# A change to a kernel

A Trainium2 kernel in Tile. Each change is traced through the code before it is run; then its result is given, and at the end why.

## The inputs

From the reference program:

~~~python
kernel_name = 'mk_sandwich_d1_jaxref_r4_d6f964'
~~~

The reference program's inputs, by name, type and shape:

~~~text
L0_attn_x: float32 [4, 1024, 256]
L0_attn_ln1_g: float32 [256]
L0_attn_ln1_b: float32 [256]
L0_attn_wq: float32 [256, 256]
L0_attn_wk: float32 [256, 256]
L0_attn_wv: float32 [256, 256]
L0_attn_wo: float32 [256, 256]
L0_attn_bo: float32 [256]
L0_attn_ln2_g: float32 [256]
L0_attn_ln2_b: float32 [256]
L0_attn_w_ff1: float32 [256, 1024]
L0_attn_b_ff1: float32 [1024]
L0_attn_w_ff2: float32 [1024, 256]
L0_attn_b_ff2: float32 [256]
L0_attn_w_d: float32 [256, 256]
L0_attn_b_d: float32 [256]
L0_ffn_norm_w: float32 [256]
L0_ffn_w1: float32 [1024, 256]
L0_ffn_w3: float32 [1024, 256]
L0_ffn_w2: float32 [256, 1024]
L0_ffn_gate_w: float32 [8, 256]
L0_ffn_a1: float32 [8, 16, 256]
L0_ffn_b1: float32 [8, 1024, 16]
L0_ffn_a3: float32 [8, 16, 256]
L0_ffn_b3: float32 [8, 1024, 16]
L0_ffn_a2: float32 [8, 16, 1024]
L0_ffn_b2: float32 [8, 256, 16]
~~~

## The kernel

This version passes the check below.

~~~python
from contextlib import ExitStack
import concourse.bass as bass
import concourse.tile as tile
from concourse import mybir
from concourse.masks import make_identity
from concourse._compat import with_exitstack
F32 = mybir.dt.float32
U32 = mybir.dt.uint32
AF = mybir.ActivationFunctionType
ALU = mybir.AluOpType
AX = mybir.AxisListType
P = 128
D = 256
DC = D // P
HEADS, DH = 4, 64
FF = 1024
FC = FF // P
E, R = 8, 16
SCALING = 2.0
QK_SCALE = DH ** -0.25
NB, NTOK = 4, 1024
TB = 4
BLK = TB * P
BPB = NTOK // BLK
NBLK = NB * BPB
V_LN1G, V_LN1B, V_LN2G, V_LN2B, V_BFF2, V_NORM, V_BFF1 = 0, 2, 4, 6, 8, 10, 12
@with_exitstack
def sandwich_kernel(
    ctx: ExitStack,
    tc: tile.TileContext,
    x: bass.AP,
    vecs: bass.AP,
    wqv: bass.AP,
    wk: bass.AP,
    wo: bass.AP,
    bo: bass.AP,
    wff1: bass.AP,
    wff2: bass.AP,
    wd: bass.AP,
    bd: bass.AP,
    a13: bass.AP,
    gate: bass.AP,
    w1: bass.AP,
    w3: bass.AP,
    b1: bass.AP,
    b3: bass.AP,
    a2: bass.AP,
    w2: bass.AP,
    b2: bass.AP,
    out: bass.AP,
):
    nc = tc.nc
    PSUM = bass.MemoryType.PSUM
    wp = ctx.enter_context(tc.tile_pool(name="wp", bufs=1))
    sm = ctx.enter_context(tc.tile_pool(name="sm", bufs=2))
    xp = ctx.enter_context(tc.tile_pool(name="xp", bufs=4))
    bp = ctx.enter_context(tc.tile_pool(name="bp", bufs=1))
    big = ctx.enter_context(tc.tile_pool(name="big", bufs=2))
    qp = ctx.enter_context(tc.tile_pool(name="qp", bufs=2))
    mp1 = ctx.enter_context(tc.tile_pool(name="mp1", bufs=1))
    mp2 = ctx.enter_context(tc.tile_pool(name="mp2", bufs=2))
    ps = ctx.enter_context(tc.tile_pool(name="ps", bufs=2, space=PSUM))
    phh = ctx.enter_context(tc.tile_pool(name="phh", bufs=2, space=PSUM))
    pyy = ctx.enter_context(tc.tile_pool(name="pyy", bufs=1, space=PSUM))
    ident = wp.tile([P, P], F32, tag="ident", name="ident")
    make_identity(nc, ident)
    ones = wp.tile([P, P], F32, tag="ones", name="ones")
    nc.gpsimd.memset(ones, 1.0)
    neghalf = wp.tile([P, 2 * TB], F32, tag="neghalf", name="neghalf")
    nc.gpsimd.memset(neghalf, -0.5)
    eidx = wp.tile([P, E, R], F32, tag="eidx", name="eidx")
    for e in range(E):
        nc.gpsimd.memset(eidx[:, e, :], float(e))
    eidx_f = eidx.rearrange("p e r -> p (e r)")
    cbds = []
    for c in range(DC):
        t = wp.tile([P, P], F32, tag=f"cbd{c}", name=f"cbd{c}")
        nc.gpsimd.memset(t, 0.0)
        cbds.append(t)
    xts = {}
    def tokens(ap, i):
        return ap[i * BLK : (i + 1) * BLK, :].rearrange("(p t) d -> p t d", t=TB)
    def load_x(i):
        xt = xp.tile([P, TB, D], F32, tag="x", name=f"x_{i}")
        nc.sync.dma_start(out=xt, in_=tokens(x, i))
        xts[i] = xt
    def load_w(eng, src, shape, name, pattern=None, **kw):
        t = wp.tile(shape, F32, tag=name, name=name)
        eng.dma_start(out=t, in_=src.rearrange(pattern, **kw) if pattern else src)
        return t
    load_x(0)
    vec = load_w(nc.scalar, vecs, [P, 20], "vec")
    wqv_s = load_w(nc.scalar, wqv, [P, DC, 2 * D], "wqv_s", "(c p) f -> p c f", p=P)
    load_x(1)
    wk_s = load_w(nc.scalar, wk, [P, DC, D], "wk_s", "(c p) f -> p c f", p=P)
    wo_s = load_w(nc.scalar, wo, [P, DC, D], "wo_s", "(c p) f -> p c f", p=P)
    bo_s = load_w(nc.scalar, bo.partition_broadcast(P), [P, D], "bo_s")
    wff2_s = mp1.tile([P, FC, D], F32, tag="actA", name="wff2_s")
    nc.sync.dma_start(out=wff2_s, in_=wff2.rearrange("(c p) f -> p c f", p=P))
    wd_s = load_w(nc.sync, wd, [P, DC, D], "wd_s", "(c p) f -> p c f", p=P)
    bd_s = load_w(nc.sync, bd.partition_broadcast(P), [P, D], "bd_s")
    wff1_s = load_w(nc.sync, wff1, [P, DC, FF], "wff1_s", "(c p) f -> p c f", p=P)
    a13_s = load_w(nc.sync, a13, [P, DC, D], "a13_s", "(c p) f -> p c f", p=P)
    gate_s = load_w(nc.sync, gate, [P, DC, E], "gate_s", "(c p) f -> p c f", p=P)
    w1_s = load_w(nc.sync, w1, [P, DC, FF], "w1_s", "(c p) f -> p c f", p=P)
    b1_s = load_w(nc.sync, b1, [P, FF], "b1_s")
    w3_s = load_w(nc.sync, w3, [P, DC, FF], "w3_s", "(c p) f -> p c f", p=P)
    b3_s = load_w(nc.sync, b3, [P, FF], "b3_s")
    a2_s = load_w(nc.sync, a2, [P, FC, P], "a2_s", "(c p) f -> p c f", p=P)
    w2_s = load_w(nc.sync, w2, [P, FC, D], "w2_s", "(c p) f -> p c f", p=P)
    b2_s = load_w(nc.sync, b2, [P, D], "b2_s")
    def psum(name):
        return ps.tile([P, BLK], F32, tag="ps", name=name)
    def blk(shape, tag, name):
        return bp.tile(shape, F32, tag=tag, name=name)
    def small(shape, tag, name, bufs=None):
        return sm.tile(shape, F32, tag=tag, name=name, **({"bufs": bufs} if bufs else {}))
    pe = [0.0]
    def mm(out_, lhsT, rhs, start, stop, **kw):
        pe[0] += 4 * max(rhs.shape[-1], 64)
        nc.tensor.matmul(out_, lhsT=lhsT, rhs=rhs, start=start, stop=stop, **kw)
    def flip(out_, in_):
        pe[0] += 2 * P
        nc.tensor.transpose(out_, in_, ident)
    def vcol(v, c):
        return vec[:, v + c : v + c + 1]
    def stats(t, name, bufs=2):
        st = small([P, TB, 6], "st", f"st_{name}")
        mv = small([P, TB, 2], "mv" if bufs == 2 else "mvl", f"mv_{name}", bufs)
        for j in range(TB):
            nc.vector.bn_stats(out=st[:, j, :], in_=t[:, j, :])
            nc.vector.bn_aggr(out=mv[:, j, :], in_=st[:, j, :])
        return mv
    def rsqrt(mv, eps, name):
        a = small([P, TB], "rsa", f"rsa_{name}", 4)
        r = small([P, TB], "rs", f"rs_{name}", 4)
        nc.vector.tensor_scalar(a, mv[:, :, 1], eps, None, ALU.add)
        nc.gpsimd.tensor_tensor(r, a, neghalf[:, 0:TB], ALU.pow)
        return a, r
    def rsqrt2(mv, eps, eps2, name, tag):
        a = small([P, 2, TB], "r2a", f"r2a_{name}", 4)
        q = small([P, TB], "r2q", f"r2q_{name}", 4)
        r = small([P, 2, TB], tag, f"r2_{name}", 6)
        nc.vector.tensor_scalar(a[:, 0, :], mv[:, :, 1], eps, None, ALU.add)
        nc.vector.reciprocal(q, a[:, 0, :])
        nc.vector.tensor_tensor(q, q, mv[:, :, 1], ALU.mult)
        nc.vector.tensor_scalar(a[:, 1, :], q, eps2, None, ALU.add)
        nc.gpsimd.tensor_tensor(
            r.rearrange("p a t -> p (a t)"), a.rearrange("p a t -> p (a t)"), neghalf, ALU.pow
        )
        nc.vector.tensor_tensor(r[:, 1, :], r[:, 1, :], r[:, 0, :], ALU.mult)
        return r
    def normalize(dst, src, mv, r):
        for j in range(TB):
            nc.vector.tensor_scalar(
                dst[:, j, :], src[:, j, :], mv[:, j, 0:1], r[:, j : j + 1],
                ALU.subtract, ALU.mult,
            )
    def transposed(src, name, evacuate):
        for c in range(DC):
            pt = psum(f"pt_{name}_{c}")
            for j in range(TB):
                flip(pt[:, j * P : (j + 1) * P], src[:, j, c * P : (c + 1) * P])
            evacuate(c, pt)
            yield 1.2 * c
    wff2d_s = wp.tile([P, FC, D], F32, tag="wff2d", name="wff2d")
    bff1_s = wp.tile([P, FC], F32, tag="bff1", name="bff1")
    cs_s = wp.tile([P, D], F32, tag="cs", name="cs")
    def prepare_attn():
        bv = small([P, DC], "bv", "bv", 1)
        pv = psum("pv")
        for v in range(DC):
            for c in range(DC):
                mm(pv[:, v : v + 1], wqv_s[:, c, D + v * P : D + (v + 1) * P], vcol(V_LN1B, c),
                   c == 0, c == DC - 1)
        nc.vector.tensor_copy(bv, pv[:, 0:DC])
        pw = psum("pw")
        for v in range(DC):
            mm(pw[:, 0:D], bv[:, v : v + 1].to_broadcast([P, P]), wo_s[:, v, :], v == 0, v == DC - 1)
        nc.vector.tensor_tensor(bo_s, bo_s, pw[:, 0:D], ALU.add)
        for c in range(DC):
            nc.vector.tensor_scalar(
                wqv_s[:, c, D : 2 * D], wqv_s[:, c, D : 2 * D], vcol(V_LN1G, c), None, ALU.mult
            )
        yield 0.0
    def prepare_ff():
        wff2T = mp1.tile([P, DC, FF], F32, tag="actB", name="wff2T")
        for c in range(DC):
            for h in range(2):
                pt = psum(f"pwt_{c}_{h}")
                for j in range(4):
                    flip(pt[:, j * P : (j + 1) * P], wff2_s[:, h * 4 + j, c * P : (c + 1) * P])
                nc.scalar.copy(wff2T[:, c, h * BLK : (h + 1) * BLK], pt)
                yield 0.5
        for f in range(0, FC, 2):
            pw = psum(f"pwd_{f}")
            for k in range(2):
                for c in range(DC):
                    mm(pw[:, k * D : (k + 1) * D], wff2T[:, c, (f + k) * P : (f + k + 1) * P],
                       wd_s[:, c, :], c == 0, c == DC - 1)
            nc.vector.tensor_copy(
                wff2d_s[:, f : f + 2, :].rearrange("p f d -> p (f d)"), pw
            )
            yield (lambda: 0 in asked) if f == 2 else 0.0
        pw = psum("pbd")
        for c in range(DC):
            mm(pw[:, 0:D], vcol(V_BFF2, c).to_broadcast([P, P]), wd_s[:, c, :], c == 0, c == DC - 1)
        nc.vector.tensor_tensor(bd_s, bd_s, pw[:, 0:D], ALU.add)
        pw = psum("pcs")
        for c in range(DC):
            mm(pw[:, 0:D], ones, wd_s[:, c, :], c == 0, c == DC - 1)
        nc.vector.tensor_copy(cs_s, pw[:, 0:D])
        yield 0.0
        pw = psum("pbf")
        for f in range(FC):
            for c in range(DC):
                mm(pw[:, f : f + 1], wff1_s[:, c, f * P : (f + 1) * P], vcol(V_LN2B, c),
                   c == 0, c == DC - 1)
        nc.vector.tensor_tensor(bff1_s, vec[:, V_BFF1 : V_BFF1 + FC], pw[:, 0:FC], ALU.add)
        for c in range(DC):
            nc.vector.tensor_scalar(
                wff1_s[:, c, :], wff1_s[:, c, :], vcol(V_LN2G, c), None, ALU.mult
            )
        yield 0.0
    qTs, norms, mixes, asked = {}, {}, {}, set()
    def front(b):
        z_t = big.tile([P, BPB * TB, D], F32, tag="big", name=f"z_{b}")
        k_t = big.tile([P, DC, NTOK], F32, tag="big", name=f"k_{b}")
        kmax = small([P, DC, BPB], "kmax", f"kmax_{b}")
        for h in range(BPB):
            i = b * BPB + h
            if i not in xts:
                load_x(i)
            mv = stats(xts[i], f"x{i}", 5)
            r = rsqrt2(mv, 1e-5, 1e-5, f"x{i}", "r2x")
            norms[i] = (mv, r)
            normalize(z_t[:, h * TB : (h + 1) * TB, :], xts[i], mv, r[:, 1, :])
        yield 9.0
        q_ts = []
        for h in range(BPB):
            i = b * BPB + h
            hT = blk([P, DC, BLK], "hT", f"hT_{i}")
            def to_h(c, pt):
                nc.scalar.activation(
                    hT[:, c, :], pt, AF.Identity, bias=vcol(V_LN1B, c), scale=vcol(V_LN1G, c)
                )
            yield from transposed(z_t[:, h * TB : (h + 1) * TB, :], f"h{i}", to_h)
            q_t = blk([P, TB, D], f"q{h}", f"q_{i}")
            q_ts.append(q_t)
            for jj in range(0, TB, 2):
                pq = psum(f"pq_{i}_{jj}")
                for j in (jj, jj + 1):
                    for c in range(DC):
                        mm(pq[:, (j - jj) * D : (j - jj + 1) * D], hT[:, c, j * P : (j + 1) * P],
                           wqv_s[:, c, 0:D], c == 0, c == DC - 1)
                q4 = pq.rearrange("p (h d) -> p h d", d=DH)
                qmax = small([P, 2 * HEADS], "qmax", f"qmax_{i}_{jj}")
                nc.vector.tensor_reduce(qmax, q4, AX.X, ALU.max)
                nc.vector.tensor_tensor(
                    q_t[:, jj : jj + 2, :].rearrange("p t (h d) -> p (t h) d", h=HEADS), q4,
                    qmax.unsqueeze(2).to_broadcast([P, 2 * HEADS, DH]), ALU.subtract,
                )
                yield 0.0
            for c in range(DC):
                pk = psum(f"pk_{i}_{c}")
                for cc in range(DC):
                    mm(pk, wk_s[:, cc, c * P : (c + 1) * P], hT[:, cc, :], cc == 0, cc == DC - 1)
                nc.vector.tensor_reduce(kmax[:, c, h : h + 1], pk, AX.X, ALU.max)
                nc.scalar.copy(k_t[:, c, h * BLK : (h + 1) * BLK], pk)
                yield 0.0
            qf = q_t.rearrange("p t d -> p (t d)")
            nc.scalar.activation(qf, qf, AF.Exp, scale=QK_SCALE)
            q16 = q_t.rearrange("p t (h d) -> p (t h) d", h=HEADS)
            qsum = small([P, TB * HEADS], "qsum", f"qsum_{i}")
            nc.vector.tensor_reduce(qsum, q16, AX.X, ALU.add)
            nc.vector.reciprocal(qsum, qsum)
            nc.vector.tensor_tensor(
                q16, q16, qsum.unsqueeze(2).to_broadcast([P, TB * HEADS, DH]), ALU.mult
            )
        asked.add(b)
        yield 1.5
        kbias = small([P, DC], "kbias", f"kbias_{b}")
        nc.vector.tensor_reduce(kbias, kmax, AX.X, ALU.max)
        nc.vector.tensor_scalar(kbias, kbias, -QK_SCALE, None, ALU.mult)
        ksum = small([P, DC], "ksum", f"ksum_{b}")
        for c in range(DC):
            nc.scalar.activation(
                k_t[:, c, :], k_t[:, c, :], AF.Exp, bias=kbias[:, c : c + 1],
                scale=QK_SCALE, accum_out=ksum[:, c : c + 1],
            )
        nc.vector.reciprocal(ksum, ksum)
        for h in range(BPB):
            i = b * BPB + h
            qT = qp.tile([P, DC, BLK], F32, tag="qT", name=f"qT_{i}")
            qTs[i] = qT
            def to_q(c, pt):
                nc.scalar.copy(qT[:, c, :], pt)
            for _ in transposed(q_ts[h], f"q{i}", to_q):
                yield 3.0 if h == 0 else 0.0
        kts = []
        for h in range(BPB):
            kt = blk([P, TB, D], ("hT", "q0")[h], f"kt_{b}_{h}")
            for jj in range(0, TB, 2):
                pt = psum(f"pkt_{b}_{h}_{jj}")
                for j in (jj, jj + 1):
                    for c in range(DC):
                        flip(pt[:, (j - jj) * D + c * P : (j - jj) * D + (c + 1) * P],
                             k_t[:, c, h * BLK + j * P : h * BLK + (j + 1) * P])
                nc.scalar.copy(kt[:, jj : jj + 2, :].rearrange("p t d -> p (t d)"), pt)
                yield 0.5
            kts.append(kt)
        zk = mix = mp1.tile([P, DC, D], F32, tag="mix", name=f"mix_{b}")
        for c in range(DC):
            pz = psum(f"pz_{b}_{c}")
            for n in range(BPB * TB):
                mm(pz[:, 0:D], z_t[:, n, c * P : (c + 1) * P], kts[n // TB][:, n % TB, :],
                   n == 0, n == BPB * TB - 1)
                if n % TB == TB - 1 and n < BPB * TB - 1:
                    yield 0.0
            nc.vector.tensor_copy(zk[:, c, :], pz[:, 0:D])
            yield 1.0 * c
        pctx = psum(f"pctx_{b}")
        for c in range(DC):
            for cc in range(DC):
                mm(pctx[:, c * P : (c + 1) * P], wqv_s[:, cc, D + c * P : D + (c + 1) * P],
                   zk[:, cc, c * P : (c + 1) * P], cc == 0, cc == DC - 1)
        for c in range(DC):
            for o in (0, DH):
                nc.vector.tensor_copy(
                    cbds[c][o : o + DH, o : o + DH], pctx[o : o + DH, c * P + o : c * P + o + DH]
                )
        yield 1.6
        pmix = psum(f"pmix_{b}")
        for c in range(DC):
            mm(pmix[:, c * D : (c + 1) * D], cbds[c], wo_s[:, c, :], True, True)
        for c in range(DC):
            nc.vector.tensor_scalar(
                mix[:, c, :], pmix[:, c * D : (c + 1) * D], ksum[:, c : c + 1], None, ALU.mult
            )
        mixes[b] = mix
        yield 1.8
    begun, fed, turned, ys = set(), set(), set(), {}
    def middle(i):
        xt, qT, mix = xts[i], qTs[i], mixes[i // BPB]
        mv, r = norms[i]
        x1 = blk([P, TB, D], "q1" if i == 1 else "x1", f"x1_{i}")
        normalize(x1, xt, mv, r[:, 0, :])
        nc.gpsimd.tensor_tensor(
            x1, x1, bo_s.unsqueeze(1).to_broadcast([P, TB, D]), ALU.add
        )
        yield 0.0
        for jj in range(0, TB, 2):
            pa = psum(f"pa_{i}_{jj}")
            for j in (jj, jj + 1):
                for c in range(DC):
                    mm(pa[:, (j - jj) * D : (j - jj + 1) * D], qT[:, c, j * P : (j + 1) * P],
                       mix[:, c, :], c == 0, c == DC - 1)
            nc.vector.tensor_tensor(
                x1[:, jj : jj + 2, :].rearrange("p t d -> p (t d)"), pa,
                x1[:, jj : jj + 2, :].rearrange("p t d -> p (t d)"), ALU.add,
            )
            yield 8.0 * (jj > 0)
        mv = stats(x1, f"x1_{i}")
        a, r = rsqrt(mv, 1e-5, f"x1_{i}")
        std = small([P, TB], "std", f"std_{i}")
        nc.vector.tensor_tensor(std, a, r, ALU.mult)
        normalize(x1, x1, mv, r)
        h2T = blk([P, DC, BLK], "h2T", f"h2T_{i}")
        def to_h2(c, pt):
            nc.scalar.copy(h2T[:, c, :], pt)
        yield lambda: i != 1 or 0 in fed
        yield from transposed(x1, f"h2_{i}", to_h2)
        begun.add(i)
        yield lambda: i - 1 in fed if i else once.done
        gs = [big.tile([P, FC // 2, BLK], F32, tag="big", name=f"g_{i}_{h}") for h in range(2)]
        for f in range(FC):
            pf = psum(f"pf_{i}_{f}")
            for c in range(DC):
                mm(pf, wff1_s[:, c, f * P : (f + 1) * P], h2T[:, c, :], c == 0, c == DC - 1)
            nc.scalar.activation(
                gs[f // 4][:, f % 4, :], pf, AF.Gelu_apprx_tanh, bias=bff1_s[:, f : f + 1]
            )
            yield 0.8 * (f == FC - 1)
        yield lambda: i == 0 or i - 1 in turned
        y = blk([P, TB, D], "y", f"y_{i}")
        for j in range(TB):
            nc.vector.scalar_tensor_tensor(
                y[:, j, :], cs_s, mv[:, j, 0:1], bd_s, ALU.mult, ALU.add
            )
        yst = small([P, TB, 6], "st", f"st_y_{i}")
        ymv = small([P, TB, 2], "mv", f"mv_y_{i}")
        for j in range(TB):
            js = slice(j * P, (j + 1) * P)
            py = psum(f"py_{i}_{j}")
            for c in range(DC):
                mm(py[:, D : 2 * D], h2T[:, c, js], wd_s[:, c, :], c == 0, c == DC - 1)
            for f in range(FC):
                mm(py[:, 0:D], gs[f // 4][:, f % 4, js], wff2d_s[:, f, :], f == 0, f == FC - 1)
            nc.vector.scalar_tensor_tensor(
                y[:, j, :], py[:, D : 2 * D], std[:, j : j + 1], y[:, j, :], ALU.mult, ALU.add
            )
            nc.vector.tensor_tensor(y[:, j, :], y[:, j, :], py[:, 0:D], ALU.add)
            nc.vector.bn_stats(out=yst[:, j, :], in_=y[:, j, :])
            nc.vector.bn_aggr(out=ymv[:, j, :], in_=yst[:, j, :])
            if j < TB - 1:
                yield 0.0
        fed.add(i)
        a, r = rsqrt(ymv, 1e-5, f"y_{i}")
        normalize(y, y, ymv, r)
        nc.vector.tensor_tensor(xt, xt, y, ALU.add)
        ys[i] = y
    moe = {}
    def route(i):
        xt = xts[i]
        mv = stats(xt, f"x3_{i}")
        r = rsqrt2(mv, 1e-5, 1e-6, f"x3_{i}", "r2t")
        t = ys[i]
        normalize(t, xt, mv, r[:, 1, :])
        yield 15.0
        yield lambda: i < 2 or i - 2 in ended
        tT = mp2.tile([P, DC, BLK], F32, tag="tT", name=f"tT_{i}")
        def to_t(c, pt):
            nc.scalar.activation(tT[:, c, :], pt, AF.Copy, scale=vcol(V_NORM, c))
        yield from transposed(t, f"t{i}", to_t)
        turned.add(i)
        pl = psum(f"pl_{i}")
        for j in range(TB):
            for c in range(DC):
                mm(pl[:, j * E : (j + 1) * E], tT[:, c, j * P : (j + 1) * P], gate_s[:, c, :],
                   c == 0, c == DC - 1)
        lg = small([P, TB, E], "lg", f"lg_{i}")
        nc.vector.tensor_copy(lg.rearrange("p t e -> p (t e)"), pl[:, 0 : TB * E])
        top = small([P, TB, 8], "top", f"top_{i}")
        at = sm.tile([P, TB, 8], U32, tag="at", name=f"at_{i}")
        for j in range(TB):
            nc.vector.max(out=top[:, j, :], in_=lg[:, j, :])
            nc.vector.max_index(out=at[:, j, :], in_max=top[:, j, :], in_values=lg[:, j, :])
        atf = small([P, TB, 8], "atf", f"atf_{i}")
        nc.vector.tensor_copy(atf, at)
        ex = small([P, TB], "ex", f"ex_{i}")
        nc.vector.tensor_tensor(ex, top[:, :, 1], top[:, :, 0], ALU.subtract)
        nc.scalar.activation(ex, ex, AF.Exp)
        den = small([P, TB], "den", f"den_{i}")
        nc.vector.tensor_scalar(den, ex, 1.0, None, ALU.add)
        nc.vector.reciprocal(den, den)
        nc.vector.tensor_tensor(den, den, ex, ALU.mult)
        sels = []
        for k in range(2):
            sel = mp1.tile([P, TB, P], F32, tag=f"sel{k}", name=f"sel_{i}_{k}")
            for j in range(TB):
                nc.vector.tensor_scalar(
                    sel[:, j, :], eidx_f, atf[:, j, k : k + 1], None, ALU.is_equal
                )
            sels.append(sel)
        yield 9.0
        masks = []
        for k in range(2):
            pm = psum(f"pm{k}_{i}")
            for j in range(TB):
                flip(pm[:, j * P : (j + 1) * P], sels[k][:, j, :])
            m = mp2.tile([P, BLK], F32, tag=f"m{k}", name=f"m{k}_{i}")
            nc.scalar.activation(m, pm, AF.Copy, scale=SCALING)
            masks.append(m)
            yield 0.0
        pm = psum(f"pmw_{i}")
        for j in range(TB):
            flip(pm[:, j * P : (j + 1) * P], den[:, j : j + 1].to_broadcast([P, P]))
        wt = mp2.tile([P, BLK], F32, tag="wt", name=f"wt_{i}")
        nc.scalar.copy(wt, pm)
        dm = mp1.tile([P, BLK], F32, tag="sel0", name=f"dm_{i}")
        nc.gpsimd.tensor_tensor(dm, masks[1], masks[0], ALU.subtract)
        yield 1.5
        us = []
        for a in range(2):
            pu = psum(f"pu_{i}_{a}")
            for c in range(DC):
                mm(pu, a13_s[:, c, a * P : (a + 1) * P], tT[:, c, :], c == 0, c == DC - 1)
            u = mp2.tile([P, 2, BLK], F32, tag=f"u{a}", name=f"u{a}_{i}")
            nc.vector.tensor_tensor(u[:, 0, :], pu, masks[0], ALU.mult)
            nc.vector.tensor_tensor(u[:, 1, :], pu, dm, ALU.mult)
            us.append(u)
            yield 1.6 * a
        moe[i] = (tT, masks, wt, us)
    ended = set()
    def experts(i):
        xt = xts[i]
        tT, masks, wt, us = moe[i]
        halves = [mp1.tile([P, FC // 2, BLK], F32, tag=t, name=f"{t}_{i}") for t in ("actA", "actB")]
        py = [pyy.tile([P, BLK], F32, tag=f"pya{k}", name=f"pya{k}_{i}") for k in range(2)]
        wbs = ((w1_s, b1_s), (w3_s, b3_s))
        def banks(n):
            return [phh.tile([P, BLK], F32, tag=f"ph{a}", name=f"ph{a}_{i}_{n}") for a in range(2)]
        def base(f):
            ph = banks(f)
            for a, (w, bw) in enumerate(wbs):
                for c in range(DC):
                    mm(ph[a], w[:, c, f * P : (f + 1) * P], tT[:, c, :], c == 0, False)
            return ph
        def inner(f, k, ph):
            for a, (w, bw) in enumerate(wbs):
                mm(ph[a], bw[:, f * P : (f + 1) * P], us[a][:, k, :], False, True,
                   **({"skip_group_check": True} if k else {}))
            th = mp2.tile([P, BLK], F32, tag="th", name=f"th_{i}_{f}_{k}")
            nc.scalar.activation(th, ph[0], AF.Tanh, scale=0.5)
            nc.vector.scalar_tensor_tensor(th, th, 1.0, ph[0], ALU.add, ALU.mult)
            act = mp2.tile([P, BLK], F32, tag=f"act{k}", name=f"act{k}_{i}_{f}")
            nc.vector.tensor_tensor(act, th, ph[1], ALU.mult)
            return act
        def down(f, acts):
            for k in range(2):
                mm(py[k], a2_s[:, f, :], acts[k], f == 0, f == FC - 1)
        pend, ph = None, base(0)
        for f in range(FC):
            a0 = inner(f, 0, ph)
            nxt = base(f + 1) if f < FC - 1 else None
            yield 0.0
            a1 = inner(f, 1, ph)
            if f:
                down(f - 1, pend)
            ac = halves[f // 4][:, f % 4, :]
            nc.gpsimd.tensor_tensor(ac, a1, a0, ALU.subtract)
            nc.gpsimd.tensor_tensor(ac, ac, wt, ALU.mult)
            nc.gpsimd.tensor_tensor(ac, ac, a0, ALU.add)
            pend, ph = (a0, a1), nxt
            yield 0.0
        o = tT.rearrange("p c n -> p (c n)").rearrange("p (t d) -> p t d", d=D)
        po = banks("o")
        def share(j):
            return po[j // 2][:, j % 2 * D : (j % 2 + 1) * D]
        def up(j, f):
            mm(share(j), halves[f // 4][:, f % 4, j * P : (j + 1) * P], w2_s[:, f, :],
               j % 2 == 0 and f == 0, False, skip_group_check=True)
        def finish(jj):
            for j in (jj, jj + 1):
                mm(share(j), ym[0][:, j * P : (j + 1) * P], b2_s, False, j % 2 == 1, skip_group_check=True)
            nc.scalar.activation(
                o[:, jj : jj + 2, :].rearrange("p t d -> p (t d)"), po[jj // 2], AF.Copy, scale=0.5
            )
        def end(jj, n):
            st = small([P, TB, 6], "st", f"st_o_{i}_{jj}")
            mv = small([P, TB, 2], "mv", f"mv_o_{i}_{jj}")
            a = small([P, TB], "rsa", f"rsa_o_{i}_{jj}", 4)
            r = small([P, TB], "rs", f"rs_o_{i}_{jj}", 4)
            for j in range(n):
                nc.vector.bn_stats(out=st[:, j, :], in_=o[:, jj + j, :])
                nc.vector.bn_aggr(out=mv[:, j, :], in_=st[:, j, :])
            nc.vector.tensor_scalar(a[:, 0:n], mv[:, 0:n, 1], 1e-5, None, ALU.add)
            nc.gpsimd.tensor_tensor(r[:, 0:n], a[:, 0:n], neghalf[:, 0:n], ALU.pow)
            for j in range(n):
                nc.vector.tensor_scalar(
                    o[:, jj + j, :], o[:, jj + j, :], mv[:, j, 0:1], r[:, j : j + 1],
                    ALU.subtract, ALU.mult,
                )
            eng = nc.gpsimd if n == TB else nc.vector
            eng.tensor_tensor(xt[:, jj : jj + n, :], xt[:, jj : jj + n, :], o[:, jj : jj + n, :], ALU.add)
            nc.sync.dma_start(out=tokens(out, i)[:, jj : jj + n, :], in_=xt[:, jj : jj + n, :])
        for j in range(2):
            for f in range(FC - 1):
                up(j, f)
        yield 0.0
        down(FC - 1, pend)
        ym = [mp2.tile([P, BLK], F32, tag="th", name=f"ym{k}_{i}") for k in range(2)]
        for k in range(2):
            nc.vector.tensor_tensor(ym[k], py[k], masks[k], ALU.mult)
        nc.vector.tensor_tensor(ym[1], ym[1], ym[0], ALU.subtract)
        nc.vector.tensor_tensor(ym[1], ym[1], wt, ALU.mult)
        nc.vector.tensor_tensor(ym[0], ym[0], ym[1], ALU.add)
        for j in range(2):
            up(j, FC - 1)
        for f in range(FC):
            up(2, f)
        yield 0.0
        finish(0)
        if i == NBLK - 1:
            end(0, 2)
        for f in range(FC):
            up(3, f)
        finish(2)
        if i == NBLK - 1:
            end(2, 2)
        else:
            end(0, TB)
        ended.add(i)
    FRONT, MIDDLE, ROUTE, EXPERTS = 27.4, 35.1, 6.4, 83.6
    idle = [0.0]
    def now():
        return pe[0] / 2400.0 + idle[0]
    class Stream:
        def __init__(self, may, cost, *gs):
            self.steps = (h for g in gs for h in g())
            self.may, self.left = may, cost
            self.ready, self.done = 0.0, False
        def can(self):
            if self.done or not self.may():
                return False
            self.may = lambda: True
            return self.ready <= now()
        def step(self):
            began = now()
            h = next(self.steps, None)
            took = now() - began
            self.left -= took
            if h is None:
                self.done, self.left = True, 0.0
            elif callable(h):
                self.may = h
            else:
                self.ready = now() + h
            return took
    def always():
        return True
    with tc.manual_schedule(engines={mybir.EngineType.PE}):
        fronts = [
            Stream(lambda b=b: b == 0 or b * BPB - 1 in fed, FRONT,
                   *([prepare_attn] if b == 0 else []), lambda b=b: front(b))
            for b in range(NB)
        ]
        once = Stream(always, 0.0, prepare_ff)
        blocks = [
            Stream(lambda n=n: n // BPB in mixes and (n < 2 or n - 1 in begun), MIDDLE + ROUTE,
                   lambda n=n: middle(n), lambda n=n: route(n))
            for n in range(NBLK)
        ]
        def sides(i):
            for n in range(max(i + 1, 0), min(i + 3, NBLK)):
                if n % BPB == 0:
                    yield fronts[n // BPB]
                yield blocks[n]
            if i < 0:
                yield once
        while not blocks[0].done:
            s = next((s for s in sides(-1) if s.can()), None)
            if s:
                s.step()
            else:
                idle[0] += 0.1
        for i in range(NBLK):
            main, credit, total = Stream(always, EXPERTS, lambda: experts(i)), 0.0, EXPERTS
            while not main.done:
                s = next((s for s in sides(i) if s.can()), None) if credit >= 0.0 else None
                if s:
                    credit -= s.step()
                    continue
                rest = sum(s.left for s in fronts + blocks if not s.done)
                rate = rest / max(main.left + EXPERTS * (NBLK - 2 - i), 10.0)
                if i + 1 < NBLK:
                    rate = max(rate, sum(
                        s.left for s in [fronts[(i + 1) // BPB], blocks[i + 1]] if not s.done
                    ) / max(main.left - 20.0, 5.0))
                credit = min(credit, 3.0) + rate * main.step()
            while i + 1 < NBLK and not blocks[i + 1].done:
                s = next((s for s in sides(i) if s.can()), None)
                if s:
                    s.step()
                else:
                    idle[0] += 0.1
_VECS = ["attn_ln1_g", "attn_ln1_b", "attn_ln2_g", "attn_ln2_b", "attn_b_ff2", "ffn_norm_w", "attn_b_ff1"]
def kernel(**inputs):
    import numpy as _np
    import concourse.bacc as _bacc
    import concourse.tile as _tile
    from concourse import mybir as _mybir
    from concourse.bass_utils import run_bass_kernel_spmd as _run
    g = {n[3:]: _np.asarray(v) for n, v in inputs.items()}
    shape = g["attn_x"].shape
    laid = {
        "x": g["attn_x"].reshape(NB * NTOK, D),
        "vecs": _np.concatenate([g[n].reshape(-1, P).T for n in _VECS], axis=1),
        "wqv": _np.concatenate([g["attn_wq"], g["attn_wv"]], axis=1),
        "wk": g["attn_wk"],
        "wo": g["attn_wo"],
        "bo": g["attn_bo"],
        "wff1": g["attn_w_ff1"],
        "wff2": g["attn_w_ff2"],
        "wd": g["attn_w_d"],
        "bd": g["attn_b_d"],
        "a13": _np.concatenate([g["ffn_a1"].reshape(E * R, D), g["ffn_a3"].reshape(E * R, D)], axis=0).T,
        "gate": g["ffn_gate_w"].T,
        "w1": g["ffn_w1"].T,
        "w3": g["ffn_w3"].T,
        "b1": g["ffn_b1"].transpose(0, 2, 1).reshape(E * R, FF),
        "b3": g["ffn_b3"].transpose(0, 2, 1).reshape(E * R, FF),
        "a2": g["ffn_a2"].reshape(E * R, FF).T,
        "w2": g["ffn_w2"].T,
        "b2": g["ffn_b2"].transpose(0, 2, 1).reshape(E * R, D),
    }
    nc = _bacc.Bacc("TRN2", target_bir_lowering=False, num_devices=1)
    arrays, args = {}, []
    for name, a in laid.items():
        a = _np.ascontiguousarray(a)
        arrays[f"in_{name}_dram"] = a
        args.append(nc.dram_tensor(f"in_{name}_dram", a.shape, _mybir.dt.from_np(a.dtype), kind="ExternalInput").ap())
    args.append(nc.dram_tensor("out_0_dram", (NB * NTOK, D), F32, kind="ExternalOutput").ap())
    with _tile.TileContext(nc) as tc:
        sandwich_kernel(tc, *args)
    r = _run(nc, [arrays], core_ids=[0])
    return r.results[0]["out_0_dram"].reshape(shape)
~~~

## The check

Each version is built for the chip and then run in the instruction-level simulator with its race detector on. The run must end, and the outputs must be finite and agree with the reference within bounds. A version can fail by a data race, a semaphore race, a deadlock, NaN or inf, wrong values, a read of memory that it has not written, or a refusal by the build. The simulator fills memory that was never written with NaN and refuses most reads of bytes that still belong to an earlier tile. Tile gives a tile its slot at its first write; tiles of one tag take their slots in the order in which the code first writes them, while other ready work may be reordered; a deadlock over slots is found when the kernel is built. The race detector takes semaphore waits and drains, with what follows from them, as order. Queue order serves between TensorE's matmuls and transposes, except in the row-tile case below; on another engine it does not order a compute instruction's write after an earlier compute instruction's read, whatever the distance. It also counts as data races, when nothing orders them, two engines on one PSUM bank and 32-partition quadrant, reads included; two matmuls from different row tiles of one tiling mode into one bank and quadrant; and two Pool instructions in which different Q7 cores both read or both write the same 16 partitions, the cores being counted from each operand's start partition. A wait on an engine's compute instruction covers its earlier compute instructions. Most reads of SBUF or PSUM bytes last written under another tensor's name are refused, padding included.

## Change 1, to the kernel above

~~~diff
--- before.py
+++ after.py
@@ -490,16 +490,27 @@
         wbs = ((w1_s, b1_s), (w3_s, b3_s))
         def banks(n):
             return [phh.tile([P, BLK], F32, tag=f"ph{a}", name=f"ph{a}_{i}_{n}") for a in range(2)]
+        def base_half(f, a, ph):
+            for c in range(DC):
+                mm(ph[a], wbs[a][0][:, c, f * P : (f + 1) * P], tT[:, c, :], c == 0, False)
         def base(f):
             ph = banks(f)
-            for a, (w, bw) in enumerate(wbs):
-                for c in range(DC):
-                    mm(ph[a], w[:, c, f * P : (f + 1) * P], tT[:, c, :], c == 0, False)
+            for a in range(2):
+                base_half(f, a, ph)
             return ph
-        def inner(f, k, ph):
-            for a, (w, bw) in enumerate(wbs):
-                mm(ph[a], bw[:, f * P : (f + 1) * P], us[a][:, k, :], False, True,
-                   **({"skip_group_check": True} if k else {}))
+        def inner(f, k, ph, between=None):
+            if between is None:
+                for a, (w, bw) in enumerate(wbs):
+                    mm(ph[a], bw[:, f * P : (f + 1) * P], us[a][:, k, :], False, True,
+                       **({"skip_group_check": True} if k else {}))
+            else:
+                for n in range(2):
+                    for r in range(2):
+                        a, rows = n ^ r, slice(64 * r, 64 * r + 64)
+                        mm(ph[a], wbs[a][1][rows, f * P : (f + 1) * P], us[a][rows, k, :],
+                           False, n == 1, skip_group_check=True)
+                    if n == 0:
+                        between()
             th = mp2.tile([P, BLK], F32, tag="th", name=f"th_{i}_{f}_{k}")
             nc.scalar.activation(th, ph[0], AF.Tanh, scale=0.5)
             nc.vector.scalar_tensor_tensor(th, th, 1.0, ph[0], ALU.add, ALU.mult)
@@ -509,27 +520,41 @@
         def down(f, acts):
             for k in range(2):
                 mm(py[k], a2_s[:, f, :], acts[k], f == 0, f == FC - 1)
+        o = tT.rearrange("p c n -> p (c n)").rearrange("p (t d) -> p t d", d=D)
+        po = None
+        def share(j):
+            return po[j // 2][:, j % 2 * D : (j % 2 + 1) * D]
+        def up(j, f):
+            mm(share(j), halves[f // 4][:, f % 4, j * P : (j + 1) * P], w2_s[:, f, :],
+               j % 2 == 0 and f == 0, False, skip_group_check=True)
         pend, ph = None, base(0)
         for f in range(FC):
-            a0 = inner(f, 0, ph)
-            nxt = base(f + 1) if f < FC - 1 else None
-            yield 0.0
-            a1 = inner(f, 1, ph)
-            if f:
-                down(f - 1, pend)
+            if i < NBLK - 2:
+                a0 = inner(f, 0, ph)
+                nxt = base(f + 1) if f < FC - 1 else None
+                yield 0.0
+                a1 = inner(f, 1, ph)
+                if f:
+                    down(f - 1, pend)
+            elif f < FC - 1:
+                nxt = banks(f + 1)
+                a0 = inner(f, 0, ph, lambda: base_half(f + 1, 0, nxt))
+                if f:
+                    down(f - 1, pend)
+                yield 0.0
+                a1 = inner(f, 1, ph, lambda: base_half(f + 1, 1, nxt))
+            else:
+                nxt = None
+                a0 = inner(f, 0, ph, lambda: down(f - 1, pend))
+                yield 0.0
+                po = banks("o")
+                a1 = inner(f, 1, ph, lambda: up(0, 0))
             ac = halves[f // 4][:, f % 4, :]
             nc.gpsimd.tensor_tensor(ac, a1, a0, ALU.subtract)
             nc.gpsimd.tensor_tensor(ac, ac, wt, ALU.mult)
             nc.gpsimd.tensor_tensor(ac, ac, a0, ALU.add)
             pend, ph = (a0, a1), nxt
             yield 0.0
-        o = tT.rearrange("p c n -> p (c n)").rearrange("p (t d) -> p t d", d=D)
-        po = banks("o")
-        def share(j):
-            return po[j // 2][:, j % 2 * D : (j % 2 + 1) * D]
-        def up(j, f):
-            mm(share(j), halves[f // 4][:, f % 4, j * P : (j + 1) * P], w2_s[:, f, :],
-               j % 2 == 0 and f == 0, False, skip_group_check=True)
         def finish(jj):
             for j in (jj, jj + 1):
                 mm(share(j), ym[0][:, j * P : (j + 1) * P], b2_s, False, j % 2 == 1, skip_group_check=True)
@@ -554,8 +579,11 @@
             eng = nc.gpsimd if n == TB else nc.vector
             eng.tensor_tensor(xt[:, jj : jj + n, :], xt[:, jj : jj + n, :], o[:, jj : jj + n, :], ALU.add)
             nc.sync.dma_start(out=tokens(out, i)[:, jj : jj + n, :], in_=xt[:, jj : jj + n, :])
+        if po is None:
+            po = banks("o")
+            up(0, 0)
         for j in range(2):
-            for f in range(FC - 1):
+            for f in range(1 if j == 0 else 0, FC - 1):
                 up(j, f)
         yield 0.0
         down(FC - 1, pend)
~~~

### Trace

1. Hunks.
- Hunk 1: `base` is split into `base_half(f, a, ph)`. `inner` gains a `between` path of four K=64 matmuls on `rows` 0:64 and 64:128 of `b1_s`/`b3_s` and `us[a]`, into `ph[n ^ r]` (pool `phh`, tags ph0 and ph1, 2 slots each, one bank per tile).
- Hunk 2: `o`, `share` and `up` move above the loop, with `po = None`. Blocks i = 6, 7 (`NBLK - 2` = 6) take the new path; at f = 7 `po = banks("o")` is taken inside the loop.
- Hunk 3: for i < 6, `po` and `up(0, 0)` are issued after the loop; j = 0 then starts at f = 1.

2. Blocks 0 to 5. The loop body is the old one. After it, `if po is None` issues `up(0, 0)`, then `range(1, 7)` for j = 0 and `range(0, 7)` for j = 1. This is the old sequence (0,0)..(0,6), (1,0)..(1,6). `share` is a closure that reads `po` at call time, after its assignment in `experts`.

3. Legality of the sliced operands. `bw[rows, ...]` is [64, 128] and `us[a][rows, k, :]` is [64, 512]; both start at partition 0 for r = 0 and at 64 for r = 1. The Trainium skill, TensorE: Matmul & The Clock Gate, states that the row tile position follows the start partition of both operands, at 0/32/64/96. So r = 0 is row tile 0 and r = 1 is row tile 64, each writing all 128 partitions of one bank.

4. Arithmetic of the split, with `a = n ^ r`:
- A: n=0, r=0, ph[0], rows 0:64
- B: n=0, r=1, ph[1], rows 64:128
- `between()`
- C: n=1, r=0, ph[1], rows 0:64
- D: n=1, r=1, ph[0], rows 64:128

ph[0] receives A + D and ph[1] receives B + C, so each sums all 128 rows once. All four have start False and add onto the `base_half` result, whose `c == 0` matmul cleared the bits and whose writes set them over 512 columns. The sums equal the old K=128 matmul up to rounding.

5. Is every `nxt` half written before `inner` adds to it? Block 6, f = 0: `ph = base(0)` takes slot 0 of both tags. `nxt = banks(1)`; `base_half(1, 0, nxt)` runs inside k = 0 and `base_half(1, 1, nxt)` inside k = 1. The lambdas run at once, so `f` and `nxt` are current. At f = 1 both halves exist. At f = 6, `banks(7)` is filled the same way. At f = 7 no `nxt` is needed.

6. Slots of `phh`. At f = 3, nxt[0] (tile 4, slot 0) needs tile 2 of ph0 released. Its last readers are the Tanh and the `scalar_tensor_tensor` of `inner(2, 1)`, which depend only on matmuls issued earlier. At f = 7, `up(0, 0)` first writes po[0] (tile 8 of ph0, slot 0), freed by the readers of f = 6; po[1] is first written at `up(2, 0)`, after the loop. No cycle forms here.

7. Slots of `act0`/`act1` (2 each) and `down`. f = 0 has no `down`; f = 1..6 issue `down(f - 1, pend)` after `inner(f, 0)`; f = 7 issues `down(6)` as `between`; `down(7)` follows the loop. That is 0..7 once each, with start at 0 and stop at 7. act0 of f = 3 takes the slot of act0 of f = 1, read by `down(1)` in trip 2 and by the GpSimd lines of trip 1, all earlier. `down` writes the `pyy` banks, which are apart from `phh`.

8. The early `up(0, 0)`. It reads `halves[0][:, 0, 0:128]`, written by GpSimd in trip 0, and `w2_s`. Its start flag clears only po[0]'s bank. `up(1, 0)` later finds columns 256:512 clear and overwrites them. `o` is only a view of `tT` and is first written in `finish`.

9. Row tiles on one bank. Within a pair, A and B go to different banks, as do C and D. Across `between()`, A (row tile 0) and D (row tile 64) both write ph[0], and B (row tile 64) and C (row tile 0) both write ph[1], in all four quadrants and in the same tiling mode. The Trainium skill, PSUM — Partial Sum Buffer, states that different row tiles cannot access one bank at the same time, that software must synchronise them, and that such writes raise a collision. What orders B before C?

10. Candidates for that order, block 6, f = 0, k = 0. The PE order is fixed by `manual_schedule`: A, B, two `base_half(1, 0, nxt)` matmuls, C, D.
- Queue order: the check excludes it across row tiles of one mode.
- Tile: two TensorE instructions on one bank get queue order only, and the row tiles here share a tile instead of having one each.
- A wait carried by the middle matmuls: the first write to nxt[0] may wait on ScalarE/VectorE readers of the slot's previous tile (po[0] of block 5). Those readers depend on matmuls issued before A, so the wait says nothing about A or B.
- A wait carried by C or D: their inputs are the tiles `us[a]` and `b1_s`/`b3_s` that A and B already read, so they bring no new wait. No other engine touches `ph` between B and C, since the Tanh comes after D.
- A chain through the full-array matmuls: B to `base_half` and `base_half` to C are each pairs of different tiling modes, where queue order serves. The check names only waits and drains as carrying over to what follows. It also counts two matmuls from different row tiles of one mode into one bank and quadrant as a race, with no exception for instructions between them. Whether the detector takes a mode change as a barrier is not in the printed lines, and the Trainium skill does not say.

On the printed lines, no wait or drain separates B from C or A from D.

11. Remaining pairs. D of k = 0 (row tile 64, ph[0]) and A of k = 1 (row tile 0, ph[0]) are separated by a real wait: A overwrites a bank read by the Tanh and the VectorE line, which waited on D. C of k = 0 and B of k = 1 are closed likewise through `nc.vector.tensor_tensor(act, th, ph[1], ALU.mult)`. At f = 7 the fillers `down(6)` and `up(0, 0)` wait only on work from trip 6 or earlier, so the gap of step 10 recurs in every trip of blocks 6 and 7.

12. Checks and space. No pool grows. The new matmuls carry `skip_group_check=True`. The `base_half` groups open with start and are next touched by these matmuls; the group check is not printed.

13. Weighing. Values, slots and first writes close in steps 2 to 8. The one open fault is the unsynchronised pair of row tiles on ph[1] (B, C) and ph[0] (A, D). It is present on every schedule and first met in block 6, f = 0. The doubt is whether the intervening full-array matmuls count as order. The forecast is a data race reported as a PSUM bank conflict.

Verdict before the run: it fails with a data race (chance of passing: 42 in 100).

### Result

The version failed with a data race.

~~~text
PsumBankConflict: PSUM bank conflict (core 0): PE WRITE(ph1_6_0_4809) and the earlier PE WRITE(ph1_6_0_4809) both use PSUM bank 4, partitions 0-31, and nothing orders them: the earlier instruction is PE instruction #1896 and engine PE is only synchronized with PE instructions through #1888. PSUM collision: two Tensor Engine matmuls from different row tiles (stationary operands at SBUF partitions 64 and 0, tiling mode 64x128) write the same PSUM bank quadrant (partitions 0-127 and 0-127) without ordering. The PE array runs different row tiles of one tiling mode concurrently; on trn2 this is NRT error 1004 (PSUM_COLLISION) at 4 or more fp32 columns per matmul and silently wrong sums at 1-2 columns.
Prior Instruction I-4817 :  PE Matmult wait:S[DVE_49]>=1211 out=[dt.float32@ph1_6_0_4809_set:[[512, 128], [1, 512]]] in=[dt.float32@u1_6_4797_set+65536:[[1024, 64], [1, 512]], dt.float32@b3_s_142_set+65536:[[1024, 64], [1, 128]]] start_tensor_calc=False stop_tensor_calc=False tile_size=(64, 128) tile_position=(64, 0) 
Current Instruction I-4820 :  PE Matmult out=[dt.float32@ph1_6_0_4809_set:[[512, 128], [1, 512]]] in=[dt.float32@u1_6_4797_set:[[1024, 64], [1, 512]], dt.float32@b3_s_142_set:[[1024, 64], [1, 128]]] start_tensor_calc=False stop_tensor_calc=True tile_size=(64, 128) tile_position=(0, 0) 
~~~

## Trying a fix

Step 9 of the trace found this fault: I-4817 is B (partitions 64:128) and I-4820 is C (0:64), both into `ph1_6_0_4809`, bank 4; PE is synchronized only through #1888, before #1896. The eight PSUM banks are taken, so the repair puts a real wait between B and C.

~~~diff
--- before.py
+++ after.py
@@ -500,4 +500,5 @@
             return ph
         def inner(f, k, ph, between=None):
+            th = mp2.tile([P, BLK], F32, tag="th", name=f"th_{i}_{f}_{k}")
             if between is None:
                 for a, (w, bw) in enumerate(wbs):
@@ -509,8 +510,8 @@
                         a, rows = n ^ r, slice(64 * r, 64 * r + 64)
                         mm(ph[a], wbs[a][1][rows, f * P : (f + 1) * P], us[a][rows, k, :],
-                           False, n == 1, skip_group_check=True)
+                           False, True, skip_group_check=True)
                     if n == 0:
+                        nc.vector.tensor_copy(th[:, 0:1], ph[1][:, 0:1])
                         between()
-            th = mp2.tile([P, BLK], F32, tag="th", name=f"th_{i}_{f}_{k}")
             nc.scalar.activation(th, ph[0], AF.Tanh, scale=0.5)
             nc.vector.scalar_tensor_tensor(th, th, 1.0, ph[0], ALU.add, ALU.mult)
~~~

The copy waits for B, which covers A; C overwrites the column it reads and so waits for the copy, and D follows C. Both crossings are ordered in every trip of blocks 6 and 7. The `th` tile adds no space, and the Tanh overwrites the copied column. With stop set, the read meets a closed group. The risks are the simulator's group rule and an order that Tile drops as redundant; both look small. Chance of passing: 84 in 100.

The patched version stopped with an error in the simulator.

~~~text
RuntimeError: Attempt to read from psum tensor ph1_6_0_4809 but that data is in the middle of an accumulation group. 
~~~

### A second try, on top of the first

The first patch fell short. The run ended before it could show whether the race is closed, at a read of `ph1_6_0_4809`, likely the new `tensor_copy` of block 6, f = 0, k = 0. `base_half` opens the bank's group with start True and no skip. B then carries stop True but also `skip_group_check=True`, and the message shows that such a stop does not close the group. In the kernel that passed, the k = 0 matmul had no skip and closed it, and only k = 1 skipped. Change 1 put the skip on all four matmuls, so the later Tanh would likely have met the same refusal. This repair lets A and B of k = 0 close both groups under the check, and keeps the skip for the matmuls that add to a closed group: C, D and all of k = 1.

~~~diff
--- before.py
+++ after.py
@@ -510,5 +510,5 @@
                         a, rows = n ^ r, slice(64 * r, 64 * r + 64)
                         mm(ph[a], wbs[a][1][rows, f * P : (f + 1) * P], us[a][rows, k, :],
-                           False, True, skip_group_check=True)
+                           False, True, **({"skip_group_check": True} if k or n else {}))
                     if n == 0:
                         nc.vector.tensor_copy(th[:, 0:1], ph[1][:, 0:1])
~~~

A and B of k = 0 each cover all 128 partitions and 512 columns of their bank, so they close what `base_half` opened, as the old k = 0 matmuls did. The copy, Tanh and later reads then meet closed groups. The values are unchanged, since stop has no arithmetic effect. The risks are a group check that minds the smaller row tile, and a race still hidden behind this error if the copy's wait does not cover A and B. Chance of passing: 83 in 100.

The patched version passed the check.

The run bears out the two parts of the repair together: the copy's wait orders the pairs, and unskipped k = 0 stops let the reads pass. The patched version was not run on a chip. It cures the fault and keeps the change's pairs, fillers and early `po`. It gives up any start of C before the VectorE copy has finished, and it adds that copy for each `inner` of blocks 6 and 7. The first forecast's "With stop set, the read meets a closed group" was false: with the skip, the stop closed nothing. Its "C overwrites the column it reads" was loose too: C has start False and adds to that column, and it waits for the copy because it writes what the copy reads.

## Why change 1 failed

The Trainium skill, PSUM — Partial Sum Buffer, gives the rule, and the message agrees: different row tiles may not access one bank at once, and software must synchronise them. The intervening full-array matmuls gave no order in the check. Before the change, one K=128 matmul per `ph[a]` meant that no row tiles shared those banks.

The second fault has its own rule: the simulator refuses a read of PSUM data whose accumulation group is still open, and a stop on a matmul with `skip_group_check=True` does not close a group that was opened without the skip. Before the change, the k = 0 matmul carried no skip and closed the group.

The skill's page measured error 1004 from 4 fp32 columns upward, and these matmuls write 512. Whether the filler matmuls alone keep the pair apart on a chip was not run.

The trace in hindsight. Steps 9 and 10 decided it: they named B and C on ph[1] in block 6, f = 0, k = 0, and found no wait or drain between them. The first result settles the doubt in steps 10 and 13: the two full-array `base_half` matmuls do not count as order. Two details slip: step 10 allows VectorE readers of po[0] of block 5, which only the ScalarE copy in `finish` reads, and step 11 says that A overwrites ph[0], where it has start False and adds. Step 12 left the group check open, and step 13 counted one open fault; the simulator's refusal in the first try showed a second, in the skips on the split matmuls. The twin pair A and D on ph[0] went unreported. The patched version ran through the later trips of steps 5 to 8 and passed.

To carry over. When a K=128 matmul is split into row-tile halves, list for each PSUM bank and 32-partition quadrant which row tiles of one tiling mode write it, and look for a separate PSUM tile per row tile, or a real wait or an explicit drain between them. Full-array matmuls issued in between do not count as order in this check. Then check that a matmul without `skip_group_check` still closes each group that was opened without it, before the first read.
